# A change to a kernel

A Trainium2 kernel in raw Bass. Each change is traced through the code before it is run; then its result is given, and at the end why.

## The inputs

From the reference program:

~~~python
kernel_name = 'mk_seq_postln_d1_jaxref_r4_eec7fc'
_drawn_inputs = setup_inputs
def setup_inputs(seed: int=0):
    np.random.seed(seed)
    _w = jnp.asarray
    def _L0_attn_setup():
        import jax, jax.numpy as jnp
        import numpy as np
        B, T, C = (2, 512, 256)
        N_HEAD = 16
        HEAD_DIM = C // N_HEAD
        ATTN_MODE = 'local'
        LOCAL_ATTN_CTX = 64
        def build_mask(n, attn_mode, local_attn_ctx):
            i = jnp.arange(n)[:, None]
            j = jnp.arange(n)[None, :]
            causal = j <= i
            if attn_mode == 'all':
                return causal
            if attn_mode == 'local':
                return causal & (j >= i - local_attn_ctx)
            if attn_mode == 'strided':
                return causal & (j % local_attn_ctx == 0)
            raise ValueError(attn_mode)
        key = jax.random.key(seed)
        k1, k2, k3 = jax.random.split(key, 3)
        s = 0.02
        return {'x': jax.random.normal(k1, (B, T, C), dtype=jnp.float32), 'W_attn': jax.random.normal(k2, (C, 3 * C), dtype=jnp.float32) * s, 'b_attn': jnp.zeros((3 * C,), dtype=jnp.float32), 'W_proj': jax.random.normal(k3, (C, C), dtype=jnp.float32) * s, 'b_proj': jnp.zeros((C,), dtype=jnp.float32)}
    _L0_attn_in = _L0_attn_setup()
    def _L0_ffn_setup():
        import jax, jax.numpy as jnp
        import numpy as np
        LN_EPS = 1e-12
        key = jax.random.key(seed)
        ks = jax.random.split(key, 8)
        B, S, H, I, E = (4, 512, 256, 1024, 8)
        sH = 1.0 / np.sqrt(H)
        sI = 1.0 / np.sqrt(I)
        return {'hidden_states': jax.random.normal(ks[0], (B, S, H), dtype=jnp.float32), 'Wr': jax.random.uniform(ks[1], (E, H), jnp.float32, -sH, sH), 'W1': jax.random.uniform(ks[2], (E, H, I), jnp.float32, -sH, sH), 'b1': jax.random.uniform(ks[3], (E, I), jnp.float32, -sH, sH), 'Wo': jax.random.uniform(ks[4], (I, H), jnp.float32, -sI, sI), 'bo': jax.random.uniform(ks[5], (H,), jnp.float32, -sI, sI), 'gamma': jnp.ones((H,), jnp.float32), 'beta': jnp.zeros((H,), jnp.float32)}
    _L0_ffn_in = _L0_ffn_setup()
    _d = {'L0_attn_x': _L0_attn_in['x'], 'L0_attn_W_attn': _L0_attn_in['W_attn'], 'L0_attn_b_attn': _L0_attn_in['b_attn'], 'L0_attn_W_proj': _L0_attn_in['W_proj'], 'L0_attn_b_proj': _L0_attn_in['b_proj'], 'L0_ffn_Wr': _L0_ffn_in['Wr'], 'L0_ffn_W1': _L0_ffn_in['W1'], 'L0_ffn_b1': _L0_ffn_in['b1'], 'L0_ffn_Wo': _L0_ffn_in['Wo'], 'L0_ffn_bo': _L0_ffn_in['bo'], 'L0_ffn_gamma': _L0_ffn_in['gamma'], 'L0_ffn_beta': _L0_ffn_in['beta']}
    _x0 = _d['L0_attn_x']
    _d['L0_attn_x'] = jax.random.normal(jax.random.fold_in(jax.random.key(seed), 1), (2, 2048, 256), dtype=_x0.dtype)
    del _x0
    return _d
def setup_inputs(seed=0):
    import zlib
    import numpy as np
    out = dict(_drawn_inputs(seed))
    spreads = {'L0_attn_b_attn': (0.0, 0.1),
     'L0_attn_b_proj': (0.0, 0.1),
     'L0_ffn_gamma': (1.0, 0.2),
     'L0_ffn_beta': (0.0, 0.1)}
    factors = {'L0_attn_W_attn': 3.177, 'L0_ffn_b1': 8.0, 'L0_ffn_bo': 5.907}
    for name, (base, spread) in spreads.items():
        noise = np.random.default_rng([zlib.crc32(name.encode()), seed]).standard_normal(out[name].shape)
        drawn = base * np.exp(spread * noise) if base else spread * noise
        out[name] = jnp.asarray(drawn.astype(out[name].dtype))
    for name, factor in factors.items():
        out[name] = (out[name] * factor).astype(out[name].dtype)
    return out
~~~

## The kernel

This version passes the check below. Parts that the changes do not touch are left out, as marked.

~~~python
import concourse.bass as bass
from concourse import mybir
from contextlib import ExitStack
def attention_then_routed_ffn(
    nc: bass.Bass,
    x: bass.AP,
    w_attn: bass.AP,
    b_attn: bass.AP,
    w_proj: bass.AP,
    b_proj: bass.AP,
    w_router: bass.AP,
    w1: bass.AP,
# ... lines 13 to 18 left out
):
    f32, f16, bf16 = mybir.dt.float32, mybir.dt.float16, mybir.dt.bfloat16
# ... lines 21 to 23 left out
    AX = mybir.AxisListType
    P = 128
    B, T, C = x.shape
    E, _, I = w1.shape
    N = B * T
    HEADS = 16
    HD = C // HEADS
    BLK = 64
    SCALE = float(HD) ** -0.5
    TILES = N // P
    SEQ = T // P
    CC = C // P
    PAIRS = HEADS // 2
# ... lines 37 to 41 left out
    LEAD = 4
    VRING = 4
    VW = 3 * HD
    IC = I // P
    HALF = P // 2
    MIXED = E // 2
    SLOT_TILES = TILES + MIXED
    ENTRIES = TILES + 2 * MIXED
    SOURCES = 3 * E
# ... lines 51 to 53 left out
    W_UP = 64.0
    W_DOWN = 1.0 / W_UP
# ... lines 56 to 61 left out
    UNITS = E * CC
    assert UNITS * 2 == TILES and TILES % 2 == 0 and SLOT_TILES % 2 == 0 and LEAD % 2 == 0 and SEQ % 2 == 0
    x_rows = x.rearrange("b (t p) c -> (b t) p c", p=P)
# ... lines 65 to 69 left out
    def wait(eng, sem, count):
        if not isinstance(count, int) or count > 0:
            eng.wait_ge(sem, count)
    ctx = ExitStack()
    with ctx:
        def sb(name, shape, dt):
            return ctx.enter_context(nc.sbuf_tensor(name, shape, dt))
        def sem(name):
# ... lines 78 to 99 stand in the diff
        ident = sb("ident", [P, P], f32)
# ... lines 101 to 103 left out
        spread = sb("spread", [P, UNITS_T, P], f16)
        before = sb("before", [P, P], bf16)
# ... lines 106 to 113 stand in the diff
        ks = [sb(f"ks{k}", [P, 2, HEADS, 2 * P], f16) for k in range(2)]
        v_odd = [sb(f"v_odd{k}", [P, PAIRS, VW], f32) for k in range(VRING)]
        v_even = [sb(f"v_even{k}", [P, PAIRS, VW], f32) for k in range(VRING)]
# ... lines 117 to 128 left out
        attT = [sb(f"attT_{s}", [P, UNITS_T, BLK], f16) for s in ("hi", "lo")]
        y = sb("y", [P, C], f32)
        stats = sb("stats", [P, 6], f32)
# ... lines 132 to 150 stand in the diff
        pad_at = sb("pad_at", [1, E], i32)
        total = sb("total", [1, E], f32)
        thresholds = sb("thresholds", [1, E, 2 * TILES + 1], f32)
# ... lines 154 to 156 left out
        begin = sb("begin", [1, SOURCES + 1], f32)
# ... lines 158 to 204 left out
        ps = ctx.enter_context(nc.psum_tensor("ps", [P, 8, 512], f32))
        def ps_x(t):
# ... lines 207 to 222 stand in the diff
        ps_sx = [ps[:, 6 + k, 0:CC * P].rearrange("p (k t) -> p k t", k=CC) for k in range(2)]
# ... lines 224 to 230 stand in the diff
        vtop_ld = [sem(f"vtop_ld{k}") for k in range(2)]
        vlow_ld = [sem(f"vlow_ld{k}") for k in range(2)]
        w1_ld = [sem(f"w1_ld{k}") for k in range(2)]
        fill_st, pad_st = sem("fill_st"), sem("pad_st")
        disp_st = [sem(f"disp_st{k}") for k in range(2)]
        consts_done, consts_step, masks_done, zeros_done, less_step = sem("consts_done"), sem("consts_step"), sem("masks_done"), sem("zeros_done"), sem("less_step")
# ... lines 237 to 243 stand in the diff
        v_done, v_out = sem("v_done"), sem("v_out")
        s_done, mx_done, mxT_done, mxT_out = sem("s_done"), sem("mx_done"), sem("mxT_done"), sem("mxT_out")
        st_done, exp_done, pv_done = sem("st_done"), sem("exp_done"), sem("pv_done")
        rden_done, rdenh_done, rdenp_done, rdenT_done, rdenT_out, att_done = sem("rden_done"), sem("rdenh_done"), sem("rdenp_done"), sem("rdenT_done"), sem("rdenT_out"), sem("att_done")
# ... lines 248 to 259 stand in the diff
        xr_ld = [sem(f"xr_ld{k}") for k in range(2)]
# ... lines 261 to 269 left out
        QK_LOADS, ATTN_LOADS, SMALL_LOADS, FFN_LOADS = 2, 3, 2, 4
        QK_STORES, ROW_STORES = 6, 3
        N_CONSTS = 1
        def apart(eng):
            eng.wait_ge(attn_w_ld, 16 * ATTN_LOADS)
        def a_tile(t):
# ... lines 276 to 282 stand in the diff
            return sum(4 + 2 * (n > 0) for n in range(g % 2, g + 1, 2))
# ... lines 284 to 297 left out
        def entries(t):
            return [t] if t < TILES else [2 * t - TILES, 2 * t - TILES + 1]
        def landed(t):
            return sum(len(entries(n)) for n in range(t % 2, t + 1, 2))
# ... lines 302 to 313 stand in the diff
            sp.dma_start(bp[:, :], b_proj.unsqueeze(0).broadcast_to([P, C])).then_inc(attn_w_ld, 16)
            def constant_rows(k):
                sp.dma_start(qs[k][1:ALIGNED:2, :, :],
                             ident_w[0:STACK, :].unsqueeze(1).broadcast_to([STACK, HEADS, 2 * P])).then_inc(rows_st[k], 16)
# ... lines 318 to 335 left out
            def stacks_begin(g):
                k = g % 2
                sp.wait_ge(qk_st[k], 16 * QK_STORES * (g // 2 + 1))
                wait(sp, st_done, 4 * (2 * g - 2))
                q, new = stack_sources(g)
                sp.dma_start(qs[k][0:ALIGNED:2, :, :].rearrange("r (h m) n -> r h (m n)", m=CC),
                             q.rearrange("r h m n -> r h (m n)")).then_inc(stack_ld[k], 16)
                windows(g, 0, new)
            def stacks_end(g):
                k = g % 2
                q, new = stack_sources(g)
                windows(g, 1, new)
                sp.dma_start(ks[k][0:ALIGNED:2, 1, :, :].rearrange("r (h m) n -> r h (m n)", m=CC),
                             new.rearrange("r h m n -> r h (m n)")).then_inc(stack_ld[k], 16)
            for it in range(FIRST, LAST + 1):
                m = it
                if a_tile(m):
                    sp.wait_ge(v_out, m + 1)
                    wait(sp, pv_done, 4 * (m - VRING) + 4)
                    sp.dma_start(v_even[m % VRING][BLK:P, :, :], v_odd[m % VRING][0:BLK, :, :])\
                        .then_inc(vtop_ld[m % 2], 16)
                    if a_tile(m + 1):
# ... lines 358 to 363 stand in the diff
                    wait(sp, w1l_done, n - 1)
                    sp.dma_start(w1_in[:, cols], w1_units[n // 2][:, cols]).then_inc(w1_ld[n % 2], 16)
# ... lines 366 to 378 stand in the diff
                    sp.dma_start(slots[E * REGION:SLOTS, :].rearrange("(j p) c -> p j c", p=P),
                                 fill[:, :].unsqueeze(1).broadcast_to([P, E, ROW])).then_inc(fill_st, 16)
                if it == 4:
# ... lines 382 to 390 stand in the diff
                    for part in range(2):
# ... lines 392 to 433 left out
        def _(pool):
# ... lines 435 to 497 left out
            link(nc.gpsimd.affine_select(out=before[:, :], in_=ones_b[:, :], compare_op=ALU.is_ge, fill=0.0,
                                         base=-1, pattern=[[1, P]], channel_multiplier=-1))
# ... lines 500 to 506 stand in the diff
                           allow_small_or_imprecise_dtypes=True)
# ... lines 508 to 517 left out
            count_up(half_no[:, :], [[1, 2 * MIXED]], TILES)
            count_up(half_up[:, :].rearrange("p (t h) -> p t h", h=2), [[1, MIXED], [1, 2]])
# ... lines 520 to 526 stand in the diff
                    pool.wait_ge(slot_done, n + 1)
                    pool.wait_ge(x1_done, n + 1)
                    nc.gpsimd.indirect_dma_start(
                        out=slots, out_offset=bass.IndirectOffsetOnAxis(ap=slot_of[n % 2][:, :], axis=0),
                        in_=row[n % 2][:, :], in_offset=None, bounds_check=SLOTS - 1, oob_is_err=False)\
                        .then_inc(disp_st[n % 2], 16)
                n = it - 2
# ... lines 534 to 548 stand in the diff
                    wait(pool, number_done, n - 2)
                    nc.gpsimd.tensor_tensor(row[n % 2][:, C:ROW], row[n % 2][:, C:ROW], two_tiles[:, :], ALU.add)\
                        .then_inc(number_done, 1)
# ... lines 552 to 593 left out
        def _(act):
# ... lines 595 to 606 left out
            for it in range(FIRST, LAST + 1):
                def exps(step):
# ... lines 609 to 614 left out
                    nc.scalar.activation(probs[:, u, :, :, :], ps_t[step].rearrange("p (i e q) -> p i e q", i=STRIPS, e=2),
                                         ACT.Exp, scale=SCALE).then_inc(exp_done, 1)
                def maxima_rows(b):
                    q = qs[it // 2 % 2][ALIGNED:P, :, it % 2 * P + b * BLK:it % 2 * P + b * BLK + BLK]
                    nc.scalar.activation(q.rearrange("p (i h) n -> p i h n", i=STRIPS),
# ... lines 620 to 650 stand in the diff
# ... lines 651 to 672 left out
                if it == FIRST + 3:
# ... lines 674 to 682 stand in the diff
# ... lines 683 to 716 left out
        def _(dve):
            dve.wait_ge(ident_done, 1)
            nc.vector.tensor_reduce(less[:, :], ident[:, 1:P:4], AX.X, ALU.add).then_inc(less_step, 1)
# ... lines 720 to 725 stand in the diff
                nc.vector.scalar_tensor_tensor(wa[1][:, k, 0:2 * C], wa_in[:, k, 0:2 * C], W_UP, wa[0][:, k, 0:2 * C],
                                               ALU.mult, ALU.subtract)
            dve.wait_ge(whi_done, 2)
            nc.vector.scalar_tensor_tensor(bqk[32:33, :], bqk_in[:, :], W_UP, bqk[0:1, :],
                                           ALU.mult, ALU.subtract).then_inc(wlo_done, 1)
            for it in range(FIRST, LAST + 1):
                def maxima(step):
# ... lines 733 to 738 left out
# ... lines 739 to 753 stand in the diff
                    dve.wait_ge(bn_done, old + 1)
                    wait(dve, rstd_done, old)
                    nc.vector.bn_aggr(meanvar[:, :], stats[:, :]).then_inc(mv_done, 1)
# ... lines 757 to 763 left out
                if a_tile(done):
# ... lines 765 to 768 left out
                    dve.wait_ge(rden_done, done + 1)
                    nc.vector.tensor_copy(rden_hi[:, :], rden[:, :]).then_inc(rdenh_done, 1)
# ... lines 771 to 804 stand in the diff
                    piece, cols = done // 2, slice(done % 2 * I // 2, (done % 2 + 1) * I // 2)
                    dve.wait_ge(w1h_done, done + 1)
# ... lines 807 to 813 left out
                if a_tile(new):
                    dve.wait_ge(qkh_done, new + 1)
                    wait(dve, qk_st[new // 2 % 2], 16 * QK_STORES * (new // 4))
                    hi, lo = (qk[new // 2 % 2][s][:, :, :, new % 2 * P:new % 2 * P + P].rearrange("p w m t -> p (w m) t")
                              for s in range(2))
# ... lines 819 to 850 stand in the diff
                                                   wo[0][:, wo_piece(it), :], ALU.mult, ALU.subtract).then_inc(wlo_done, 1)
            step = [0]
            def link(ins):
# ... lines 854 to 860 stand in the diff
                                         thresholds[:, :, :], ALU.is_gt))
            link(nc.vector.tensor_tensor(full_runs, total[:, :].unsqueeze(2).broadcast_to([1, E, TILES]),
# ... lines 863 to 955 left out
        def _(pe):
# ... lines 957 to 968 left out
            for it in range(FIRST, LAST + 1):
# ... lines 970 to 995 left out
                def scores_t(step):
# ... lines 997 to 1007 left out
                    for i in range(STRIPS):
                        for e in range(2):
                            at = i * P + e * BLK
# ... lines 1011 to 1017 stand in the diff
                    c, b, u = unit(step)
                    pe.wait_ge(exp_done, 4 * done + step + 1)
# ... lines 1020 to 1034 left out
                    last.then_inc(pv_done, 1)
                scores(0)
                scores(1)
# ... lines 1038 to 1047 stand in the diff
                values(1)
                for t in turned(it):
                    pe.wait_ge(xin_ld[t % 3], 16 * (t // 3 + 1))
                    if t >= LEAD:
                        pe.wait_ge(qkh_done, t)
                        pe.wait_ge(qkl_done, t)
# ... lines 1054 to 1080 stand in the diff
                    for m in range(CC):
                        last = nc.tensor.transpose(ps_mx[:, :, m, :], mx[it % 2][:, :], ident_b[:, :])
                    last.then_inc(mxT_done, 1)
                def queries_keys(ms):
# ... lines 1085 to 1093 left out
                    for m in ms:
# ... lines 1095 to 1097 left out
                        last = product(dst, [(wa[0][:, k, cols], wa[1][:, k, cols]) for k in range(CC)],
                                       [(xT[new % 4][0][:, k, :], xT[new % 4][1][:, k, :]) for k in range(CC)], start=False)
                    if ms[-1] == 2 * CC - 1:
                        last.then_inc(qk_done, 1)
# ... lines 1102 to 1108 stand in the diff
                            last = mm(ps_rden[r, u, :], spread[:, u, r], rden_parts[:, :], start=True, stop=True,
                                      tile_position=(0, 32 * i), skip_group_check=True)
                    last.then_inc(rdenT_done, 1)
                if it < 0:
# ... lines 1113 to 1139 stand in the diff
                    pe.wait_ge(xa_ld[p], 16 * landed(j + 2))
                    wait(pe, sl_done, j + 1)
                    for k in range(CC):
                        last = nc.tensor.transpose(ps_sx[p][:, k, :], xa[p][:, k * P:(k + 1) * P], ident[:, :])
# ... lines 1144 to 1209 left out
~~~

## The check

Each version is built for the chip and then run in the instruction-level simulator with its race detector on. The run must end, and the outputs must be finite and agree with the reference within bounds. A version can fail by a data race, a semaphore race, a deadlock, NaN or inf, wrong values, a read of memory that it has not written, or a refusal by the build. The simulator fills memory that was never written with NaN and refuses most reads of bytes that still belong to an earlier tile.

## Change 1, to the kernel above

~~~diff
--- before.py
+++ after.py
@@ -78,22 +78,26 @@
             return ctx.enter_context(nc.semaphore(name))
         wa_in = sb("wa_in", [P, CC, 3 * C], f32)
         bqk_in = sb("bqk_in", [1, 2 * C], f32)
-        wa = [sb(f"wa_{s}", [P, CC, 3 * C], f16) for s in ("hi", "lo")]
-        wp = [sb(f"wp_{s}", [P, CC, C], f16) for s in ("hi", "lo")]
+        wa = [sb(f"wa_{s}", [P, CC, 3 * C + E], f16) for s in ("hi", "lo")]
+        wp = [sb(f"wp_{s}", [P, CC, C + E], f16) for s in ("hi", "lo")]
         wo = [sb(f"wo_{s}", [P, IC, C], f16) for s in ("hi", "lo")]
         w1s = [sb(f"w1_{s}", [P, UNITS, I], f16) for s in ("hi", "lo")]
         w1_in = sb("w1_in", [P, I], f32)
         wp_in = w1s[1][:, UNITS - 5, :].bitcast(f32).rearrange("p (k c) -> p k c", c=C)
+        wpT = w1s[1][:, UNITS - 6, :].bitcast(f32).rearrange("p (c r) -> p c r", c=CC)
+        bvT, bpT = (w1s[1][:, UNITS - 7, n * 2 * C:(n + 1) * 2 * C].bitcast(f32).rearrange("p (k t) -> p k t", k=CC)
+                    for n in range(2))
         wo_in = w1s[1][:, UNITS - 4:UNITS, :].rearrange("p u i -> p (u i)").bitcast(f32).rearrange("p (k c) -> p k c", c=C)
         bqk = sb("bqk", [P, 2 * C], f16)
         ones16 = sb("ones16", [P, P], f16)
         bv = sb("bv", [P, C], f32)
-        bv_up = sb("bv_up", [P, C], f32)
         bp = sb("bp", [P, C], f32)
         past_bias = sb("past_bias", [P, 2, C], f32)
         bo, bet = past_bias[:, 0, :], past_bias[:, 1, :]
         gam = sb("gam", [P, C], f32)
         wr_in = sb("wr_in", [E, C], f32)
+        wr_mean = sb("wr_mean", [E, 1], f32)
+        lb = sb("lb", [P, E], f32)
         wrT = sb("wrT", [P, CC, E], f32)
         b1_in = sb("b1_in", [E * IC, P], f32)
         b1T = sb("b1T", [P, E * IC], f32)
@@ -106,8 +110,10 @@
         ones_b = sb("ones_b", [P, P], bf16)
         fill = sb("fill", [P, ROW], f32)
         power, zero, eps_outer, eps_ffn = (sb(n, [P, 1], f32) for n in ("power", "zero", "eps_outer", "eps_ffn"))
-        xin = [sb(f"xin{k}", [P, C], f32) for k in range(3)]
-        xres = [sb(f"xres{k}", [P, C], f32) for k in range(2)]
+        XRING = 9
+        xin = [sb(f"xin{k}", [P, C], f32) for k in range(6)]
+        wa_room = wa_in[:, :, :].rearrange("p k n -> p (k n)")
+        xin = [b[:, :] for b in xin] + [wa_room[:, k * C:(k + 1) * C] for k in range(XRING - 6)]
         xT = [[sb(f"xT{k}_{s}", [P, CC, P], f16) for s in ("hi", "lo")] for k in range(4)]
         qk = [[sb(f"qk{k}_{s}", [P, 2, CC, 2 * P], f16) for s in ("hi", "lo")] for k in range(2)]
         qs = [sb(f"qs{k}", [P, HEADS, 2 * P], f16) for k in range(2)]
@@ -132,19 +138,20 @@
         meanvar = sb("meanvar", [P, 2], f32)
         veps = sb("veps", [P, 1], f32)
         rstd = sb("rstd", [P, 1], f32)
-        x1T = sb("x1T", [P, CC, P], f32)
+        less_mean = sb("less_mean", [P, 1], f32)
+        shift_by = sb("shift_by", [P, 1], f32)
         row = [sb(f"row{k}", [P, ROW], f32) for k in range(2)]
         two_tiles = sb("two_tiles", [P, 1], f32)
+        lx = sb("lx", [P, 4, E], f32)
         logits = sb("logits", [P, E], f32)
         desc = sb("desc", [P, E], f32)
         top = sb("top", [P, 1], f32)
         pick = sb("pick", [P, E], f32)
         first = sb("first", [P, 1], f32)
         onehot = sb("onehot", [P, E], bf16)
-        next_slot = sb("next_slot", [P, E], f32)
-        place = sb("place", [P, E], f32)
+        place = [sb(f"place{k}", [P, 2, E], f32) for k in range(2)]
+        next_slot = place[1 - TILES % 2][:, 1, :]
         placed = sb("placed", [P, E], f32)
-        slot_f = sb("slot_f", [P, 1], f32)
         slot_of = [sb(f"slot_of{k}", [P, 1], i32) for k in range(2)]
         region_at = sb("region_at", [1, E], f32)
         table_in = sb("table_in", [1, 1], f32)
@@ -207,16 +214,19 @@
             return ps[:, 0 if t >= LEAD else 4 + t % 2, 0:CC * P].rearrange("p (k t) -> p k t", k=CC)
         def ps_qk(t):
             return ps[:, 6 if t < LEAD and t % 2 else 0, :].rearrange("p (w m t) -> p w m t", w=2, m=CC)
-        ps_x1 = ps[:, 1, 0:CC * P].rearrange("p (k t) -> p k t", k=CC)
-        ps_proj = ps[:, 1, 0:C]
-        ps_v = ps[:, 1, 0:C]
+        ps_proj = ps[:, 1, 0:C + E]
+        ps_v = ps[:, 1, 0:C + E]
         ps_s = [ps[:, k, :] for k in (2, 5, 2, 3)]
         ps_t = [ps[:, k, :] for k in (4, 5, 3, 4)]
         ps_num = ps[:, 6, 0:UNITS_T * BLK].rearrange("p (u q) -> p u q", u=UNITS_T)
         ps_den = ps[:, 6, 448:448 + BLK]
         ps_rden = ps[:, 7, 0:UNITS_T * BLK].rearrange("p (u q) -> p u q", u=UNITS_T)
-        ps_lg = ps[:, 7, 0:E]
-        ps_rank = ps[:, 7, 0:2 * E]
+        ps_rank = ps[:, 7, C:C + 2 * E].rearrange("p (a e) -> p a e", a=2)
+        ps_wpT = ps[:, 2, :].rearrange("p (c r) -> p c r", c=CC)
+        ps_bT = [ps[:, b, 0:C].rearrange("p (k t) -> p k t", k=CC) for b in (3, 2)]
+        ps_bp = ps[:, 3, C:2 * C]
+        ps_wr = ps[:, 7, 320:320 + CC * E].rearrange("p (k e) -> p k e", k=CC)
+        ps_lb = ps[:, 7, 384:384 + E]
         ps_mx = ps[0:P - ALIGNED, 2, 0:P].bitcast(bf16).rearrange("p (e m n) -> p e m n", e=2, m=CC)
         ps_h = [ps[:, 2 * k:2 * k + 2, :] for k in range(2)]
         ps_y = [ps[:, 4 + k, 0:C] for k in range(2)]
@@ -224,7 +234,6 @@
         qk_w_ld, v_w_ld, attn_w_ld = sem("qk_w_ld"), sem("v_w_ld"), sem("attn_w_ld")
         small_ld, ffn_w_ld = sem("small_ld"), sem("ffn_w_ld")
         xin_ld = [sem(f"xin_ld{k}") for k in range(3)]
-        xres_ld = [sem(f"xres_ld{k}") for k in range(2)]
         rows_st = [sem(f"rows_st{k}") for k in range(2)]
         qk_st = [sem(f"qk_st{k}") for k in range(2)]
         stack_ld = [sem(f"stack_ld{k}") for k in range(2)]
@@ -237,7 +246,8 @@
         ident_done, bqk_clear = sem("ident_done"), sem("bqk_clear")
         last_done = sem("last_done")
         window_done = [sem(f"window_done{k}") for k in range(2)]
-        whi_done, wlo_done, bvup_done = sem("whi_done"), sem("wlo_done"), sem("bvup_done")
+        whi_done, wlo_done = sem("whi_done"), sem("wlo_done")
+        centre_step, turned_out, bias_done, lb_done = sem("centre_step"), sem("turned_out"), sem("bias_done"), sem("lb_done")
         setupT_done, setupT_out = sem("setupT_done"), sem("setupT_out")
         xT_done, xh_done, xl_done = sem("xT_done"), sem("xh_done"), sem("xl_done")
         qk_done, qkh_done, qkl_done = sem("qk_done"), sem("qkh_done"), sem("qkl_done")
@@ -248,12 +258,12 @@
         ah_done, al_done = sem("ah_done"), sem("al_done")
         proj_done, xrb_done, y_done = sem("proj_done"), sem("xrb_done"), sem("y_done")
         bn_done, mv_done, rstd_done = sem("bn_done"), sem("mv_done"), sem("rstd_done")
-        x1_done, number_done, x1T_done, x1T_out = sem("x1_done"), sem("number_done"), sem("x1T_done"), sem("x1T_out")
-        lg_done, lg_out = sem("lg_done"), sem("lg_out")
+        x1_done, number_done, shift_done = sem("x1_done"), sem("number_done"), sem("shift_done")
+        lx_done, lg_done = sem("lx_done"), sem("lg_done")
         w1h_done, w1l_done = sem("w1h_done"), sem("w1l_done")
         top_done, pick_done, first_done, onehot_done = sem("top_done"), sem("pick_done"), sem("first_done"), sem("onehot_done")
-        rank_done, place_done, next_done, placed_done = sem("rank_done"), sem("place_done"), sem("next_done"), sem("placed_done")
-        slotf_done, slot_done, pads_known = sem("slotf_done"), sem("slot_done"), sem("pads_known")
+        rank_done, place_done, placed_done = sem("rank_done"), sem("place_done"), sem("placed_done")
+        slot_done, pads_known = sem("slot_done"), sem("pads_known")
         table_step, bases_known, slots_known = sem("table_step"), sem("bases_known"), sem("slots_known")
         number_out = sem("number_out")
         xa_ld = [sem(f"xa_ld{k}") for k in range(2)]
@@ -276,7 +286,7 @@
             return 0 <= t < TILES
         def upto(t):
             return min(t + 1, TILES)
-        FIRST, LAST = -LEAD, TILES + 3
+        FIRST, LAST = -LEAD, TILES + 2
         def unit(step):
             return step % CC, step // CC, 2 * (step % CC) + step // CC
         def stack_loads(g):
@@ -302,12 +312,12 @@
         block = ctx.enter_context(nc.Block())
         @block.sync
         def _(sp):
-            sp.dma_start(xin[0][:, :], x_rows[0]).then_inc(xin_ld[0], 16)
+            sp.dma_start(xin[0], x_rows[0]).then_inc(xin_ld[0], 16)
             w_attn_in = w_attn.rearrange("(k p) n -> p k n", p=P)
             sp.dma_start(wa_in[:, :, 0:2 * C], w_attn_in[:, :, 0:2 * C]).then_inc(qk_w_ld, 16)
             sp.dma_start(bqk_in[:, :], b_attn[0:2 * C].unsqueeze(0)).then_inc(qk_w_ld, 16)
             for k in range(1, 3):
-                sp.dma_start(xin[k][:, :], x_rows[k]).then_inc(xin_ld[k], 16)
+                sp.dma_start(xin[k], x_rows[k]).then_inc(xin_ld[k], 16)
             sp.dma_start(wa_in[:, :, 2 * C:3 * C], w_attn_in[:, :, 2 * C:3 * C]).then_inc(v_w_ld, 16)
             sp.dma_start(bv[:, :], b_attn[2 * C:3 * C].unsqueeze(0).broadcast_to([P, C])).then_inc(attn_w_ld, 16)
             sp.dma_start(wp_in, w_proj.rearrange("(k p) n -> p k n", p=P)).then_inc(attn_w_ld, 16)
@@ -358,6 +368,12 @@
                         wait(sp, pv_done, 4 * (m + 1 - VRING) + 4)
                         sp.dma_start(v_even[(m + 1) % VRING][0:BLK, :, :], v_odd[m % VRING][BLK:P, :, :])\
                             .then_inc(vlow_ld[(m + 1) % 2], 16)
+                if it % 2 == 0 and a_tile(it + 2):
+                    stacks_begin((it + 2) // 2)
+                    if it < 0:
+                        stacks_end((it + 2) // 2)
+                if it % 2 == 1 and it > 0 and a_tile(it + 1):
+                    stacks_end((it + 1) // 2)
                 n = it
                 if a_tile(n):
                     cols = slice(n % 2 * I // 2, (n % 2 + 1) * I // 2)
@@ -366,13 +382,10 @@
                 n = it + LEAD + 2
                 if a_tile(n) and n > 2:
                     wait(sp, xT_done, n - 2)
-                    sp.dma_start(xin[n % 3][:, :], x_rows[n]).then_inc(xin_ld[n % 3], 16)
-                if it % 2 == 0 and a_tile(it + 2):
-                    stacks_begin((it + 2) // 2)
-                    if it < 0:
-                        stacks_end((it + 2) // 2)
-                if it % 2 == 1 and it > 0 and a_tile(it + 1):
-                    stacks_end((it + 1) // 2)
+                    wait(sp, y_done, n + 1 - XRING)
+                    if 6 <= n < XRING:
+                        sp.wait_ge(wlo_done, 2)
+                    sp.dma_start(xin[n % XRING], x_rows[n]).then_inc(xin_ld[n % 3], 16)
                 if it == FIRST + 2:
                     constant_rows(1)
                 if it == 2:
@@ -382,9 +395,6 @@
                     sp.dma_start(wo_in, w_out.rearrange("(k p) n -> p k n", p=P)).then_inc(ffn_w_ld, 16)
                     for dst, src in ((bo, b_out), (gam[:, :], gamma), (bet, beta)):
                         sp.dma_start(dst, src.unsqueeze(0).broadcast_to([P, C])).then_inc(ffn_w_ld, 16)
-                if a_tile(it):
-                    wait(sp, y_done, it - 1)
-                    sp.dma_start(xres[it % 2][:, :], x_rows[it]).then_inc(xres_ld[it % 2], 16)
                 n = it + LEAD
                 if n % 2 == 1 and a_tile(n):
                     g = n // 2
@@ -500,7 +510,7 @@
             for k in range(2):
                 nc.gpsimd.iota(row[k][:, C:ROW], pattern=[[0, 1]], base=k * P, channel_multiplier=1,
                                allow_small_or_imprecise_dtypes=True)
-            for start in (next_slot[:, :], region_at[:, :], begin[:, 0:E]):
+            for start in (place[1][:, 1, :], region_at[:, :], begin[:, 0:E]):
                 nc.gpsimd.iota(start, pattern=[[REGION, E]], base=0, channel_multiplier=0,
                                allow_small_or_imprecise_dtypes=True)
             nc.gpsimd.iota(desc[:, :], pattern=[[-1, E]], base=E, channel_multiplier=0,
@@ -520,7 +530,7 @@
             count_up(second[:, :].rearrange("p (t h) -> p t h", h=2), [[0, MIXED], [HALF, 2]]).then_inc(consts_done, 1)
             pool.wait_ge(attn_w_ld, 16 * ATTN_LOADS)
             for it in range(FIRST, LAST + 1):
-                n = it - 4
+                n = it - 3
                 if a_tile(n):
                     apart(pool)
                     wait(pool, number_done, n - 1)
@@ -534,15 +544,20 @@
                 if a_tile(n):
                     pool.wait_ge(mv_done, n + 1)
                     wait(pool, x1_done, n)
+                    nc.gpsimd.tensor_tensor(less_mean[:, :], zero[:, :], meanvar[:, 0:1], ALU.subtract)
                     nc.gpsimd.tensor_tensor(veps[:, :], meanvar[:, 1:2], eps_outer[:, :], ALU.add)\
                         .then_inc(veps_done, 1)
                     pool.wait_ge(veps_done, n + 1)
                     nc.gpsimd.tensor_tensor(rstd[:, :], veps[:, :], power[:, :], ALU.pow).then_inc(rstd_done, 1)
+                    pool.wait_ge(rstd_done, n + 1)
+                    nc.gpsimd.tensor_tensor(shift_by[:, :], less_mean[:, :], rstd[:, :], ALU.mult)\
+                        .then_inc(shift_done, 1)
                 n = it - 1
                 if a_tile(n):
-                    pool.wait_ge(xres_ld[n % 2], 16 * (n // 2 + 1))
-                    nc.gpsimd.tensor_tensor(xres[n % 2][:, :], xres[n % 2][:, :], bp[:, :], ALU.add)\
-                        .then_inc(xrb_done, 1)
+                    if n == 0:
+                        pool.wait_ge(bias_done, 1)
+                    pool.wait_ge(xT_done, n + 1)
+                    nc.gpsimd.tensor_tensor(xin[n % XRING], xin[n % XRING], bp[:, :], ALU.add).then_inc(xrb_done, 1)
                 n = it - 2
                 if a_tile(n) and n >= 2:
                     wait(pool, disp_st[n % 2], 16 * (n // 2))
@@ -620,31 +635,41 @@
                                          ps_mx.rearrange("p e m n -> p (e m) n").unsqueeze(1)
                                          .broadcast_to([P - ALIGNED, STRIPS, 2 * CC, BLK]),
                                          ACT.Copy, scale=1.0 / ONE).then_inc(mxT_out, 1)
-                new, old, routed = it + LEAD, it - 2, it - 3
+                new, old = it + LEAD, it - 2
                 for t in turned(it):
                     act.wait_ge(xT_done, t + 1)
                     wait(act, v_done, t - 3)
                     nc.scalar.activation(xT[t % 4][0][:, :, :], ps_x(t), ACT.Copy).then_inc(xh_done, 1)
-                if a_tile(routed):
-                    act.wait_ge(lg_done, routed + 1)
-                    wait(act, onehot_done, routed)
-                    nc.scalar.activation(logits[:, :], ps_lg, ACT.Copy).then_inc(lg_out, 1)
                 if it == FIRST + 1:
                     act.wait_ge(v_w_ld, 16)
                     nc.scalar.activation(wa[0][:, :, 2 * C:3 * C], wa_in[:, :, 2 * C:3 * C], ACT.Copy, scale=W_UP)\
                         .then_inc(whi_done, 1)
                 if it == FIRST + 2:
                     act.wait_ge(setupT_done, 1)
-                    nc.scalar.activation(wrT[:, :, :], ps[:, 1, 0:CC * E].rearrange("p (k e) -> p k e", k=CC), ACT.Copy)
+                    ps_wrT = ps[:, 1, 0:CC * E].rearrange("p (k e) -> p k e", k=CC)
+                    nc.scalar.activation(wa[0][:, :, 3 * C:3 * C + E], ps_wrT, ACT.Copy, scale=W_UP)
+                    nc.scalar.activation(wrT[:, :, :], ps_wrT, ACT.Copy)
                     nc.scalar.activation(b1T[:, :], ps[:, 1, P:P + E * IC], ACT.Copy).then_inc(setupT_out, 1)
+                if it == FIRST + 3:
+                    act.wait_ge(setupT_done, 3)
+                    nc.scalar.activation(wp[0][:, :, C:C + E], ps_wr, ACT.Copy, scale=W_UP)
                     act.wait_ge(attn_w_ld, 16 * ATTN_LOADS)
-                    nc.scalar.activation(bv_up[:, :], bv[:, :], ACT.Copy, scale=W_UP).then_inc(bvup_done, 1)
-                if it == FIRST + 3:
-                    nc.scalar.activation(wp[0][:, :, :], wp_in, ACT.Copy, scale=W_UP).then_inc(whi_done, 1)
+                    nc.scalar.activation(wp[0][:, :, 0:C], wp_in, ACT.Copy, scale=W_UP).then_inc(whi_done, 1)
                 if wo_piece(it):
                     act.wait_ge(ffn_w_ld, 16 * FFN_LOADS)
                     nc.scalar.activation(wo[0][:, wo_piece(it), :], wo_in[:, wo_piece(it), :], ACT.Copy, scale=W_UP)\
                         .then_inc(whi_done, 1)
+                if a_tile(it + 1):
+                    m = it + 1
+                    act.wait_ge(v_done, m + 1)
+                    if m == 0:
+                        act.wait_ge(consts_done, N_CONSTS)
+                    wait(act, pv_done, 4 * (m - VRING) + 4)
+                    wait(act, vtop_ld[m % 2], 16 * ((m - VRING) // 2 + 1))
+                    wait(act, vlow_ld[(m + 1) % 2], 16 * ((m - VRING) // 2 + 1))
+                    nc.scalar.activation(
+                        v_odd[m % VRING][:, :, :].rearrange("p s (e d) -> p s e d", d=HD)[:, :, 0:3:2, :],
+                        ps_v[:, 0:C].rearrange("p (s e d) -> p s e d", e=2, d=HD), ACT.Copy).then_inc(v_out, 1)
                 cur = a_tile(it)
                 if cur:
                     act.wait_ge(mxT_done, it + 1)
@@ -674,9 +699,11 @@
                     window_rows(1, 0)
                     window_rows(1, 1)
                 if a_tile(old):
-                    act.wait_ge(x1T_done, old + 1)
-                    wait(act, lg_done, old)
-                    nc.scalar.activation(x1T[:, :, :], ps_x1, ACT.Copy).then_inc(x1T_out, 1)
+                    act.wait_ge(y_done, old + 1)
+                    act.wait_ge(shift_done, old + 1)
+                    wait(act, disp_st[old % 2], 16 * (old // 2))
+                    nc.scalar.activation(row[old % 2][:, 0:C], y[:, :], ACT.Identity, bias=shift_by[:, :], scale=rstd[:, :])\
+                        .then_inc(x1_done, 1)
                 if cur:
                     exps(2)
                     exps(3)
@@ -720,6 +747,12 @@
             dve.wait_ge(less_step, 1)
             nc.vector.tensor_scalar(less[:, :], less[:, :], -1.0, None, ALU.mult).then_inc(less_step, 1)
             dve.wait_ge(less_step, 2)
+            dve.wait_ge(small_ld, 16 * SMALL_LOADS)
+            nc.vector.tensor_reduce(wr_mean[:, :], wr_in[:, :], AX.X, ALU.add).then_inc(centre_step, 1)
+            dve.wait_ge(centre_step, 1)
+            nc.vector.tensor_scalar(wr_mean[:, :], wr_mean[:, :], 1.0 / C, None, ALU.mult).then_inc(centre_step, 1)
+            dve.wait_ge(centre_step, 2)
+            nc.vector.tensor_scalar(wr_in[:, :], wr_in[:, :], wr_mean[:, :], None, ALU.subtract).then_inc(centre_step, 1)
             nc.vector.memset(ks[0][0:ALIGNED, 0, :, 0:BLK], 0.0).then_inc(zeros_done, 1)
             dve.wait_ge(whi_done, 1)
             for k in range(CC):
@@ -739,15 +772,22 @@
                     nc.vector.tensor_reduce(mx[it % 2][:, at:at + STRIPS],
                                             ps_s[step].rearrange("p (i k) -> p i k", k=P), AX.X, ALU.max)\
                         .then_inc(mx_done, 1)
-                new, done, old, routed = it + LEAD, it - 1, it - 2, it - 3
+                new, done, old = it + LEAD, it - 1, it - 2
+                def router_x(m):
+                    dve.wait_ge(v_done, m + 1)
+                    wait(dve, lg_done, m - 3)
+                    nc.vector.tensor_tensor(lx[:, m % 4, :], ps_v[:, C:C + E], lb[:, :], ALU.add).then_inc(lx_done, 1)
                 maxima(0)
                 maxima(1)
                 if a_tile(old):
                     dve.wait_ge(proj_done, old + 1)
                     dve.wait_ge(xrb_done, old + 1)
                     wait(dve, x1_done, old)
-                    nc.vector.scalar_tensor_tensor(y[:, :], ps_proj, W_DOWN, xres[old % 2][:, :],
+                    nc.vector.scalar_tensor_tensor(y[:, :], ps_proj[:, 0:C], W_DOWN, xin[old % XRING],
                                                    ALU.mult, ALU.add).then_inc(y_done, 1)
+                    dve.wait_ge(lx_done, old + 1)
+                    wait(dve, pick_done, old)
+                    nc.vector.tensor_tensor(logits[:, :], ps_proj[:, C:C + E], lx[:, old % 4, :], ALU.add).then_inc(lg_done, 1)
                     dve.wait_ge(y_done, old + 1)
                     nc.vector.bn_stats(stats[:, :], y[:, :]).then_inc(bn_done, 1)
                     apart(dve)
@@ -771,34 +811,18 @@
                     dve.wait_ge(rdenh_done, done + 1)
                     nc.vector.scalar_tensor_tensor(rden_parts[:, :], rden_hi[:, :], less[:, :], rden[:, :],
                                                    ALU.mult, ALU.add).then_inc(rdenp_done, 1)
-                if a_tile(it + 1):
-                    m = it + 1
-                    dve.wait_ge(v_done, m + 1)
-                    if m == 0:
-                        dve.wait_ge(bvup_done, 1)
-                    wait(dve, pv_done, 4 * (m - VRING) + 4)
-                    wait(dve, vtop_ld[m % 2], 16 * ((m - VRING) // 2 + 1))
-                    wait(dve, vlow_ld[(m + 1) % 2], 16 * ((m - VRING) // 2 + 1))
-                    nc.vector.tensor_tensor(
-                        v_odd[m % VRING][:, :, :].rearrange("p s (e d) -> p s e d", d=HD)[:, :, 0:3:2, :],
-                        ps_v.rearrange("p (s e d) -> p s e d", e=2, d=HD),
-                        bv_up[:, :].rearrange("p (s e d) -> p s e d", e=2, d=HD), ALU.add).then_inc(v_out, 1)
+                if a_tile(it + 1) and it + 1 > 0:
+                    router_x(it + 1)
                 if a_tile(old):
-                    dve.wait_ge(rstd_done, old + 1)
-                    wait(dve, x1T_done, old - 1)
-                    wait(dve, disp_st[old % 2], 16 * (old // 2))
-                    nc.vector.tensor_scalar(row[old % 2][:, 0:C], y[:, :], meanvar[:, 0:1], rstd[:, :],
-                                            ALU.subtract, ALU.mult).then_inc(x1_done, 1)
-                if a_tile(routed):
-                    dve.wait_ge(lg_out, routed + 1)
+                    dve.wait_ge(lg_done, old + 1)
                     nc.vector.tensor_reduce(top[:, :], logits[:, :], AX.X, ALU.max).then_inc(top_done, 1)
-                    dve.wait_ge(top_done, routed + 1)
+                    dve.wait_ge(top_done, old + 1)
                     nc.vector.scalar_tensor_tensor(pick[:, :], logits[:, :], top[:, :], desc[:, :],
                                                    ALU.is_equal, ALU.mult).then_inc(pick_done, 1)
-                    dve.wait_ge(pick_done, routed + 1)
+                    dve.wait_ge(pick_done, old + 1)
                     nc.vector.tensor_reduce(first[:, :], pick[:, :], AX.X, ALU.max).then_inc(first_done, 1)
-                    dve.wait_ge(first_done, routed + 1)
-                    wait(dve, rank_done, routed)
+                    dve.wait_ge(first_done, old + 1)
+                    wait(dve, rank_done, old)
                     nc.vector.tensor_scalar(onehot[:, :], desc[:, :], first[:, :], None, ALU.is_equal)\
                         .then_inc(onehot_done, 1)
                 if a_tile(done):
@@ -819,32 +843,47 @@
                     nc.vector.scalar_tensor_tensor(lo, ps_qk(new).rearrange("p w m t -> p (w m) t"), W_DOWN, hi,
                                                    ALU.mult, ALU.subtract)\
                         .then_inc(qkl_done, 1)
-                if a_tile(routed):
-                    dve.wait_ge(rank_done, routed + 1)
-                    wait(dve, next_done, routed)
-                    nc.vector.tensor_tensor(place[:, :], ps_rank[:, 0:E], next_slot[:, :], ALU.add)\
+                if a_tile(old):
+                    dve.wait_ge(rank_done, old + 1)
+                    nc.vector.tensor_tensor(place[old % 2][:, :, :], ps_rank,
+                                            place[1 - old % 2][:, 1:2, :].broadcast_to([P, 2, E]), ALU.add)\
                         .then_inc(place_done, 1)
-                    nc.vector.tensor_tensor(next_slot[:, :], ps_rank[:, E:2 * E], next_slot[:, :], ALU.add)\
-                        .then_inc(next_done, 1)
-                    dve.wait_ge(place_done, routed + 1)
-                    dve.wait_ge(onehot_done, routed + 1)
-                    nc.vector.tensor_tensor(placed[:, :], place[:, :], onehot[:, :], ALU.mult).then_inc(placed_done, 1)
-                    dve.wait_ge(placed_done, routed + 1)
-                    nc.vector.tensor_reduce(slot_f[:, :], placed[:, :], AX.X, ALU.add).then_inc(slotf_done, 1)
+                    dve.wait_ge(place_done, old + 1)
+                    dve.wait_ge(onehot_done, old + 1)
+                    nc.vector.tensor_tensor(placed[:, :], place[old % 2][:, 0, :], onehot[:, :], ALU.mult)\
+                        .then_inc(placed_done, 1)
                     apart(dve)
-                    dve.wait_ge(slotf_done, routed + 1)
-                    wait(dve, disp_st[routed % 2], 16 * (routed // 2))
-                    nc.vector.tensor_copy(slot_of[routed % 2][:, :], slot_f[:, :]).then_inc(slot_done, 1)
+                    dve.wait_ge(placed_done, old + 1)
+                    wait(dve, disp_st[old % 2], 16 * (old // 2))
+                    nc.vector.tensor_reduce(slot_of[old % 2][:, :], placed[:, :], AX.X, ALU.max).then_inc(slot_done, 1)
                 if it == FIRST + 1:
                     dve.wait_ge(whi_done, 3)
                     for k in range(CC):
                         last = nc.vector.scalar_tensor_tensor(wa[1][:, k, 2 * C:3 * C], wa_in[:, k, 2 * C:3 * C], W_UP,
                                                               wa[0][:, k, 2 * C:3 * C], ALU.mult, ALU.subtract)
                     last.then_inc(wlo_done, 1)
+                if it == FIRST + 2:
+                    dve.wait_ge(setupT_out, 1)
+                    nc.vector.scalar_tensor_tensor(wa[1][:, :, 3 * C:3 * C + E],
+                                                   ps[:, 1, 0:CC * E].rearrange("p (k e) -> p k e", k=CC), W_UP,
+                                                   wa[0][:, :, 3 * C:3 * C + E], ALU.mult, ALU.subtract).then_inc(wlo_done, 1)
+                    dve.wait_ge(setupT_done, 2)
+                    nc.vector.tensor_copy(wpT, ps_wpT)
+                    nc.vector.tensor_copy(bvT, ps_bT[0]).then_inc(turned_out, 1)
                 if it == FIRST + 3:
+                    dve.wait_ge(setupT_done, 3)
+                    nc.vector.tensor_tensor(bp[:, :], ps_bp, bp[:, :], ALU.add).then_inc(bias_done, 1)
                     dve.wait_ge(whi_done, 4)
-                    nc.vector.scalar_tensor_tensor(wp[1][:, :, :], wp_in, W_UP, wp[0][:, :, :],
+                    nc.vector.scalar_tensor_tensor(wp[1][:, :, C:C + E], ps_wr, W_UP, wp[0][:, :, C:C + E],
+                                                   ALU.mult, ALU.subtract)
+                    nc.vector.scalar_tensor_tensor(wp[1][:, :, 0:C], wp_in, W_UP, wp[0][:, :, 0:C],
                                                    ALU.mult, ALU.subtract).then_inc(wlo_done, 1)
+                    dve.wait_ge(setupT_done, 4)
+                    nc.vector.tensor_copy(bpT, ps_bT[1]).then_inc(turned_out, 1)
+                    dve.wait_ge(setupT_done, 5)
+                    nc.vector.tensor_scalar(lb[:, :], ps_lb, W_UP, None, ALU.mult).then_inc(lb_done, 1)
+                    dve.wait_ge(lb_done, 1)
+                    router_x(0)
                 if wo_piece(it):
                     dve.wait_ge(whi_done, 5 + it - WO_AT)
                     nc.vector.scalar_tensor_tensor(wo[1][:, wo_piece(it), :], wo_in[:, wo_piece(it), :], W_UP,
@@ -854,7 +893,7 @@
                 step[0] += 1
                 ins.then_inc(table_step, 1)
                 dve.wait_ge(table_step, step[0])
-            dve.wait_ge(next_done, TILES)
+            dve.wait_ge(place_done, TILES)
             nc.vector.tensor_copy(pad_at[:, :], next_slot[0:1, :]).then_inc(pads_known, 1)
             link(nc.vector.tensor_tensor(total[:, :], next_slot[0:1, :], region_at[:, :], ALU.subtract))
             link(nc.vector.tensor_tensor(over, total[:, :].unsqueeze(2).broadcast_to([1, E, 2 * TILES + 1]),
@@ -1011,7 +1050,7 @@
                             last = mm(ps_t[step][:, at:at + BLK], keys(it, c, i, e, b), queries(it, c, i, e, b),
                                       start=i + e == 0 and not first, stop=i + e == STRIPS, skip_group_check=True)
                     last.then_inc(st_done, 1)
-                done, old, routed, new = it - 1, it - 2, it - 3, it + LEAD
+                done, old, new = it - 1, it - 2, it + LEAD
                 def values(step):
                     if not a_tile(done):
                         return
@@ -1038,10 +1077,10 @@
                 values(0)
                 if a_tile(old):
                     pe.wait_ge(al_done, old + 1)
-                    wait(pe, x1T_out, old)
                     wait(pe, v_out, upto(it))
+                    wait(pe, lx_done, upto(it))
                     if old == 0:
-                        pe.wait_ge(wlo_done, 3)
+                        pe.wait_ge(wlo_done, 4)
                     product(ps_proj, [tuple(attT[s][:, 2 * c:2 * c + 2, :].rearrange("p b q -> p (b q)") for s in range(2))
                                       for c in range(CC)],
                             [(wp[0][:, c, :], wp[1][:, c, :]) for c in range(CC)]).then_inc(proj_done, 1)
@@ -1054,27 +1093,18 @@
                     else:
                         wait(pe, xl_done, t - 1)
                     for k in range(CC):
-                        last = nc.tensor.transpose(ps_x(t)[:, k, :], xin[t % 3][:, k * P:(k + 1) * P], ident[:, :])
+                        last = nc.tensor.transpose(ps_x(t)[:, k, :], xin[t % XRING][:, k * P:(k + 1) * P], ident[:, :])
                     last.then_inc(xT_done, 1)
-                if a_tile(routed):
-                    pe.wait_ge(x1T_out, routed + 1)
-                    wait(pe, rdenT_out, upto(it - 2))
-                    wait(pe, next_done, routed)
-                    for k in range(CC):
-                        last = mm(ps_lg, x1T[:, k, :], wrT[:, k, :], start=k == 0, stop=k == CC - 1)
-                    last.then_inc(lg_done, 1)
                 scores(2)
                 scores(3)
                 values(2)
                 if a_tile(it + 1):
                     m = it + 1
                     if m == 0:
-                        pe.wait_ge(consts_done, N_CONSTS)
-                        pe.wait_ge(setupT_out, 1)
-                        pe.wait_ge(wlo_done, 2)
-                    wait(pe, y_done, old + 1)
+                        pe.wait_ge(wlo_done, 3)
+                    wait(pe, lg_done, old + 1)
                     product(ps_v, [(xT[m % 4][0][:, k, :], xT[m % 4][1][:, k, :]) for k in range(CC)],
-                            [(wa[0][:, k, 2 * C:3 * C], wa[1][:, k, 2 * C:3 * C]) for k in range(CC)]).then_inc(v_done, 1)
+                            [(wa[0][:, k, 2 * C:3 * C + E], wa[1][:, k, 2 * C:3 * C + E]) for k in range(CC)]).then_inc(v_done, 1)
                 values(3)
                 if a_tile(it):
                     pe.wait_ge(mx_done, 4 * it + 4)
@@ -1102,7 +1132,7 @@
                 queries_keys((0, 1, 2))
                 if a_tile(done):
                     pe.wait_ge(rdenp_done, done + 1)
-                    wait(pe, lg_out, routed + 1)
+                    wait(pe, rdenT_out, done)
                     for u in range(UNITS_T):
                         for i in range(STRIPS):
                             r = slice(32 * i, 32 * i + 32)
@@ -1113,27 +1143,47 @@
                     queries_keys((3,))
                 if it == FIRST:
                     pe.wait_ge(small_ld, 16 * SMALL_LOADS)
+                    pe.wait_ge(centre_step, 3)
                     for k in range(CC):
                         nc.tensor.transpose(ps[:, 1, k * E:(k + 1) * E], wr_in[:, k * P:(k + 1) * P], ident[0:E, 0:E])
                     nc.tensor.transpose(ps[:, 1, P:P + E * IC], b1_in[:, :], ident[0:E * IC, 0:E * IC])\
                         .then_inc(setupT_done, 1)
+                if it == FIRST + 2:
+                    pe.wait_ge(attn_w_ld, 16 * ATTN_LOADS)
+                    for c in range(CC):
+                        for k in range(CC):
+                            nc.tensor.transpose(ps_wpT[:, c, k * P:(k + 1) * P], wp_in[:, k, c * P:(c + 1) * P], ident[:, :])
+                    for k in range(CC):
+                        last = nc.tensor.transpose(ps_bT[0][:, k, :], bv[:, k * P:(k + 1) * P], ident[:, :])
+                    last.then_inc(setupT_done, 1)
+                if it == FIRST + 3:
+                    pe.wait_ge(turned_out, 1)
+                    pe.wait_ge(setupT_out, 1)
+                    for k in range(CC):
+                        for c in range(CC):
+                            mm(ps_wr[:, k, :], wpT[:, c, k * P:(k + 1) * P], wrT[:, c, :], start=c == 0, stop=c == CC - 1)
+                    for k in range(CC):
+                        last = mm(ps_bp, bvT[:, k, :], wp_in[:, k, :], start=k == 0, stop=k == CC - 1)
+                    last.then_inc(setupT_done, 1)
+                    pe.wait_ge(bias_done, 1)
+                    for k in range(CC):
+                        last = nc.tensor.transpose(ps_bT[1][:, k, :], bp[:, k * P:(k + 1) * P], ident[:, :])
+                    last.then_inc(setupT_done, 1)
+                    pe.wait_ge(turned_out, 2)
+                    for k in range(CC):
+                        last = mm(ps_lb, bpT[:, k, :], wrT[:, k, :], start=k == 0, stop=k == CC - 1)
+                    last.then_inc(setupT_done, 1)
                 scores_t(0)
                 scores_t(1)
                 if it >= 0:
                     queries_keys((3,))
-                if a_tile(old):
-                    pe.wait_ge(x1_done, old + 1)
-                    pe.wait_ge(v_out, upto(it + 1))
-                    for k in range(CC):
-                        last = nc.tensor.transpose(ps_x1[:, k, :], row[old % 2][:, k * P:(k + 1) * P], ident[:, :])
-                    last.then_inc(x1T_done, 1)
                 scores_t(2)
                 scores_t(3)
-                if a_tile(routed):
-                    pe.wait_ge(onehot_done, routed + 1)
-                    wait(pe, rdenT_out, upto(done))
-                    mm(ps_rank[:, 0:E], before[:, :], onehot[:, :], start=True, stop=True)
-                    mm(ps_rank[:, E:2 * E], ones_b[:, :], onehot[:, :], start=True, stop=True).then_inc(rank_done, 1)
+                if a_tile(old):
+                    pe.wait_ge(onehot_done, old + 1)
+                    wait(pe, place_done, old)
+                    mm(ps_rank[:, 0, :], before[:, :], onehot[:, :], start=True, stop=True)
+                    mm(ps_rank[:, 1, :], ones_b[:, :], onehot[:, :], start=True, stop=True).then_inc(rank_done, 1)
             TURNS, AHEAD = 17, 3
             def body3(j, p, load, up, down, norm, emit):
                 if load:
~~~

### Trace

1. The diff in order.
- Buffers: `wa`, `wp` widen by E=8 columns. `wpT`, `bvT`, `bpT` lie in `w1s[1]` units 10 and 9. `bv_up`, `xres`, `x1T`, `slot_f` go. `xin` becomes a ring of 9, three of them in `wa_in`. `place` is doubled, and `next_slot` is an alias of it.
- PSUM: `ps_proj`, `ps_v` are 264 columns of bank 1. `ps_rank` moves to bank 7 columns 256-271. The setup views use banks 2, 3 and 7.
- SP: stack DMAs move ahead of the x load, which gains `y_done` and `wlo_done` waits.
- Pool: dispatch at it-3, `shift_by`, bias add in place in `xin`.
- ACT: v copy, row normalisation, router weight columns.
- DVE: centring of `wr_in`, `router_x`, logits, joint `place`, reduce straight into `slot_of`.
- PE: router matmuls become extra columns, and setup matmuls are added. LAST is TILES+2.

2. Ring of `xin`. Tile 9 goes to slot 0 and waits `y_done` 9+1-9=1, so y of tile 0 has been formed. Tile 31 uses slot 4 and waits `y_done` 23, which covers tile 22. That y waits `xrb_done`, which covers Pool's in-place add, and that add waits `xT_done`. On `xin_ld[n % 3]`, load n waits `xT_done` n-2, so tile n-3 was transposed and its load had landed. Two loads therefore never share one semaphore in flight.

3. Are the `wa_in` slots free? Tiles 6-8 wait `wlo_done` 2. The second increment follows both DVE splits, and each split waited for the ACT hi copy. The three slots take 768 of 1536 floats.

4. Setup areas. UNITS is 16. `wpT` takes 512 floats = 2048 bytes, one unit. `bvT` and `bpT` take 1024 bytes each in unit 9. `wp_in` is unit 11 and `wo_in` is 12-15, so nothing overlaps. The w1 low half reaches unit 9 at tile 18, long after setup.

5. Setup chain at it=-4, -2, -1. `centre_step` reaches 3 before the `wr_in` transposes. PE counts `setupT_done` 1 (bank 1), 2 (wpT, bvT), 3 (`ps_wr`, `ps_bp`), 4 (bp transposed), 5 (`ps_lb`). Bank 3 is rewritten only after `turned_out` 1. Bank 7 gets `ps_lb` after `turned_out` 2; DVE issued that copy after `whi_done` 4 and its own `ps_wr` read, so ACT has left bank 7. `wrT` is guarded by `setupT_out`. `wlo_done` is now 1 qk, 2 v, 3 router columns, 4 wp; PE waits 3 before v(0) and 4 before the first projection, which match. The number of later `wlo_done` waits in left-out lines is not visible.

6. Algebra. Attention weights sum to one, so dropping bv from v and adding bv·Wp to bp is exact in real arithmetic. `ps_bp` comes from the broadcast bv, giving the same row on all partitions. Logits are W_UP times (x·wr + att·Wp·wr + bias·wr) with wr centred. Subtracting the mean of y then has no effect, and a positive rstd cannot alter the argmax. The logits feed only `top`, `pick` and `first`. The hi/lo split leaves errors near 1e-6, so only a near tie could flip.

7. Row. `ACT.Identity` gives y*rstd + (-mean*rstd), with both scalars [P,1] in SBUF. `shift_done` follows `rstd_done`, and Pool's next write waits `x1_done`. `meanvar` is rewritten after `rstd_done` old, later in Pool's queue than the `less_mean` read. `y` waits `x1_done`.

8. Is `ps_v` overwritten before both readers are through? For old >= 0 the projection waits `v_out` and `lx_done` upto(it), and v waits `lg_done` old+1, so the y and logits reads are over. At it=0 there is no projection. v(1) follows the transposes of t=4, which wait `qkh_done` 4. ACT makes that after `v_out` for tile 0, since its place can only be in the left-out lines further down. `router_x(0)` ends DVE's it=-1. PE's `scores(2)` reuses bank 2 of `scores(0)`, so it must follow `maxima(0)`, later than `router_x(0)` on DVE. The wait itself stands in left-out lines. At it=1, `qkl_done` 5 follows `router_x(1)`, and that gap closes.

9. Counters. `lx` slot m%4 waits `lg_done` m-3, so tile m-4 was consumed. `place[0]` at tile 0 reads `place[1][:,1]`, the iota. Tile 1 reads `place[0][:,1]`, already waited through `place_done` 1. Tile 31 writes `place[1]`, and `next_slot` is `place[1-0]`, the right half. `place_done` TILES guards the table. `ps_rank` waits `place_done` old before rewriting. The max over `placed` equals the single nonnegative slot, and the int32 output is exact.

10. Removed waits. `consts_done` moves from PE to ACT before `v_out` 1. PE's use of `spread` and `before` comes after `qkh_done` or `v_out`, which carry it. The removed `lg_out` wait on rden becomes `rdenT_out` done, covering the earlier read. `number_done` n-1 matches tiles 2..n, added one trip before dispatch. The last dispatch, n=31, falls at it=34=LAST.

11. Cycle? ACT at it waits `v_done` it+2. PE's v needs `lg_done` of DVE's old block and exps of the previous trip, both earlier. ACT's row waits Pool. Pool waits `slot_done` from DVE's previous trip, whose rank needed only ACT's `exps(0)`, which precede that trip's row. SP's stack DMAs need `qk_st` from trip it-1. No cycle.

12. Bank sharing. ACT's v copy (columns 0-255) and DVE's `router_x` (256-263) both wait `v_done` m+1, so two reads of bank 1 can coincide. The Trainium skill's PSUM page says that such reads collide on the chip. The bytes are disjoint and neither writes, so a detector that orders conflicting bytes has nothing to report; one that applies the bank rule to reads would. Rank writes to bank 7 no longer wait `rdenT_out`, while rden is columns 0-255. The rden reader is left out, so its order against `scores_t(2)` stays open.

13. Space: `xin` grows 3 KiB while `xres`, `bv_up` and `x1T` free 4 KiB; the small tensors add well under 1 KiB.

14. Weighing. No byte conflict, miscount or cycle was found. The riskiest new access is `router_x` on bank 1 beside ACT's copy: its overwrite is closed by `wait(pe, lx_done, upto(it))`, but the bank-level meeting of two reads is not closed. The forecast is a pass, with a bank conflict as the main alternative.

Verdict before the run: it passes the check (chance of passing: 68 in 100).

### Result

The version failed with a data race.

~~~text
PsumBankConflict: PSUM bank conflict (core 0): DVE READ(ps) and the earlier Activation READ(ps) both use PSUM bank 1, partitions 0-31, and nothing orders them: the earlier instruction is Activation instruction #37 and engine DVE is only synchronized with Activation instructions through #36.
Prior Instruction I-4310 : ACT Activation wait:S[v_done]>=2 out=[dt.float32@v_odd1_set:[[384, 128], [48, 8], [32, 2], [1, 16]]] in=[dt.float32@ps_set+512:[[4096, 128], [1, 256]], 0, 1, 0] func=ActivationFunctionType.Copy  update:S[v_out]++1
Current Instruction I-8485 : DVE TensorTensor wait:S[v_done]>=2 out=[dt.float32@lx_set+8:[[32, 128], [1, 8]]] in=[dt.float32@ps_set+768:[[4096, 128], [1, 8]], dt.float32@lb_set:[[8, 128], [1, 8]]] op=AluOpType.add  update:S[lx_done]++1
~~~

## Trying a fix

Step 12 found this meeting. The message's Activation instruction is ACT's v copy (256 columns, `v_out`); its DVE instruction is `router_x(1)` (8 columns at 768, `lx_done`). Both wait only for `v_done` 2. The repair here orders them: `router_x` waits `v_out` too. Step 12's bank-7 gap also gets its `rdenT_out` wait back.

~~~diff
--- before.py
+++ after.py
@@ -775,4 +775,5 @@
                 new, done, old = it + LEAD, it - 1, it - 2
                 def router_x(m):
+                    dve.wait_ge(v_out, m + 1)
                     dve.wait_ge(v_done, m + 1)
                     wait(dve, lg_done, m - 3)
@@ -1183,4 +1184,5 @@
                     pe.wait_ge(onehot_done, old + 1)
                     wait(pe, place_done, old)
+                    wait(pe, rdenT_out, upto(done))
                     mm(ps_rank[:, 0, :], before[:, :], onehot[:, :], start=True, stop=True)
                     mm(ps_rank[:, 1, :], ones_b[:, :], onehot[:, :], start=True, stop=True).then_inc(rank_done, 1)
~~~

ACT increments `v_out` once per tile, so m + 1 puts its read before DVE's. That copy precedes `exps` in ACT's trip and waits for nothing DVE does after `router_x`, so no cycle is seen. The rank wait stood at the same place before the change, with the same count. The remaining risk is a second fault hidden behind the first: the late `wlo_done` counts, the dispatch tail, or an order resting on left-out lines. Chance of passing: 80 in 100.

The patched version passed the check.

The run confirms that waiting for `v_out` orders the two bank-1 reads; the patched version was not run on a chip. This cures the fault. It gives up the overlap of DVE's small add with ACT's copy, and DVE now also stands behind whatever that copy waits for. The kept `v_done` wait is redundant. The `rdenT_out` hunk was not tested alone: the reader of `ps_rden` is in left-out lines, so it may add more order than needed. Of the change, only the removal of that one `rdenT_out` wait is taken back.

## Why change 1 failed

The deciding rule, which the message itself states, is that two engines on one PSUM bank and the same partitions need an order, even read against read on disjoint columns. Before the change DVE alone evacuated `ps_v`, in one instruction per tile, so there was no second reader to order.

A chip would be exposed too: by the Trainium skill's PSUM page, such reads raise `PSUM_COLLISION` when they overlap in time, mostly with wrong data.

The trace in hindsight. Step 12 found the pair and then let it go: "The bytes are disjoint and neither writes, so a detector that orders conflicting bytes has nothing to report". It also named a detector that applies the bank rule to reads, but step 14 still forecast a pass with that meeting unclosed. The check's description names data races without saying whether bank conflicts count; the run shows that they do.

The two waits on `v_done` m+1, with no `v_out` wait in `router_x`, made this failure the likelier forecast. Only a wait in the left-out lines of DVE's trip could still have ordered the pair. Step 8 tested only whether PE overwrites the bank too soon, never the readers against each other.

Step 12 also left open the rank matmuls in bank 7, whose `rdenT_out` wait was removed. The patched version has that wait again, but the message concerns only bank 1. Whether its absence would have been reported was not run, and the reader's lines are left out.

The recounted slots, the 3 KiB growth against 4 KiB freed, and the last dispatch at 34 hold.

To carry over. When a change splits the evacuation of one PSUM result between ScalarE and VectorE, check that a wait, direct or through a chain of other waits, puts one read after the other's completion. Disjoint columns and read-only access do not excuse two engines in the same bank and quadrant.
